# GNN adjacency layer: bias-vector and update-weight load queues, early x-plus-bias on VectorE, PSUM placement of the heavy-row source features, and the ScalarE tail schedule

A Trainium2 kernel in raw Bass, reviewed for correctness before it was run.

## The reference

~~~python
import numpy as np
import jax
import jax.numpy as jnp
def _softmax(x, axis=-1):
    return jax.nn.softmax(x, axis=axis)
def _gelu(x):
    return jax.nn.gelu(x, approximate=True)
def _silu(x):
    return jax.nn.silu(x)
def _sigmoid(x):
    return jax.nn.sigmoid(x)
def _layernorm(x, axis=-1, eps=1e-05):
    m = jnp.mean(x, axis=axis, keepdims=True)
    v = jnp.var(x, axis=axis, keepdims=True)
    return (x - m) / jnp.sqrt(v + eps)
def _scatter_add(tgt, idx, src, axis=0):
    return tgt.at[idx].add(src)
def _segment_sum(src, seg, n):
    return jax.ops.segment_sum(src, seg, n)
kernel_name = 'mk_adj_resnorm_d1_adj_r2_6d6bda'
def setup_inputs(seed: int=0):
    np.random.seed(seed)
    _w = jnp.asarray
    def _rec_inputs():
        import jax
        import jax.numpy as jnp
        _gk = jax.random.key(seed)
        x = -0.003407 + 1.001 * jax.random.normal(jax.random.fold_in(_gk, 1), (1354, 128), jnp.float32)
        _w = (1.0 + jnp.arange(1354, dtype=jnp.float32)) ** (-0.5)
        _w = _w / _w.mean()
        _pij = jnp.clip(0.0014771 * _w[:, None] * _w[None, :], 0.0, 1.0)
        _a = jax.random.uniform(jax.random.fold_in(_gk, 2), (1354, 1354)) < _pij
        _a = jnp.logical_or(_a, jnp.swapaxes(_a, -1, -2))
        _a = jnp.logical_or(_a, jnp.eye(1354, dtype=bool))
        _af = _a.astype(jnp.float32)
        _af = _af * jax.random.uniform(jax.random.fold_in(_gk, 3), (1354, 1354), jnp.float32, 0.05, 1)
        adj = _af
        return (x, adj)
    x, adj = _rec_inputs()
    def _L0_gnn_setup():
        import jax, jax.numpy as jnp
        import numpy as np
        LN_EPS = 1e-05
        key = jax.random.key(seed)
        ks = jax.random.split(key, 6)
        N, D = (512, 128)
        return {'node_feats': jax.random.normal(ks[0], (N, D), dtype=jnp.float32), 'adj': jax.random.uniform(ks[1], (N, N), dtype=jnp.float32), 'msg_w': jax.random.normal(ks[2], (D, 2 * D), dtype=jnp.float32) * 0.05, 'msg_b': jax.random.normal(ks[3], (D,), dtype=jnp.float32) * 0.05, 'upd_w': jax.random.normal(ks[4], (D, 2 * D), dtype=jnp.float32) * 0.05, 'upd_b': jax.random.normal(ks[5], (D,), dtype=jnp.float32) * 0.05, 'ln_w': jnp.ones((D,), dtype=jnp.float32), 'ln_b': jnp.zeros((D,), dtype=jnp.float32)}
    _L0_gnn_all = _L0_gnn_setup()
    _L0_gnn_in = {k: v for k, v in _L0_gnn_all.items() if k in ('msg_w', 'msg_b', 'upd_w', 'upd_b', 'ln_w', 'ln_b')}
    del _L0_gnn_all
    return {'x': x, 'adj': adj, 'L0_gnn_msg_w': _L0_gnn_in['msg_w'], 'L0_gnn_msg_b': _L0_gnn_in['msg_b'], 'L0_gnn_upd_w': _L0_gnn_in['upd_w'], 'L0_gnn_upd_b': _L0_gnn_in['upd_b'], 'L0_gnn_ln_w': _L0_gnn_in['ln_w'], 'L0_gnn_ln_b': _L0_gnn_in['ln_b']}
def reference(x, adj, L0_gnn_msg_w, L0_gnn_msg_b, L0_gnn_upd_w, L0_gnn_upd_b, L0_gnn_ln_w, L0_gnn_ln_b):
    import jax
    import jax.numpy as jnp
    def _L0_gnn_ref(node_feats, adj, msg_w, msg_b, upd_w, upd_b, ln_w, ln_b):
        import jax, jax.numpy as jnp
        import numpy as np
        LN_EPS = 1e-05
        D = node_feats.shape[-1]
        s = node_feats @ msg_w[:, :D].T
        d = node_feats @ msg_w[:, D:].T
        messages = jax.nn.gelu(s[:, None, :] + d[None, :, :] + msg_b, approximate=False)
        aggregated = jnp.einsum('ijd,ij->id', messages, adj)
        combined = jnp.concatenate([node_feats, aggregated], axis=-1)
        new_feats = combined @ upd_w.T + upd_b
        h = jax.nn.gelu(new_feats, approximate=False) + node_feats
        mu = jnp.mean(h, axis=-1, keepdims=True)
        var = jnp.var(h, axis=-1, keepdims=True)
        return (h - mu) / jnp.sqrt(var + LN_EPS) * ln_w + ln_b
    x = _layernorm(x + _L0_gnn_ref(x, adj, L0_gnn_msg_w, L0_gnn_msg_b, L0_gnn_upd_w, L0_gnn_upd_b, L0_gnn_ln_w, L0_gnn_ln_b), axis=-1)
    return x
_drawn_inputs = setup_inputs
def setup_inputs(seed=0):
    import zlib
    import numpy as np
    out = dict(_drawn_inputs(seed))
    spreads = {'L0_gnn_ln_w': (1.0, 0.2), 'L0_gnn_ln_b': (0.0, 0.1)}
    factors = {'L0_gnn_msg_b': 3.884, 'L0_gnn_upd_b': 2.909}
    for name, (base, spread) in spreads.items():
        noise = np.random.default_rng([zlib.crc32(name.encode()), seed]).standard_normal(out[name].shape)
        drawn = base * np.exp(spread * noise) if base else spread * noise
        out[name] = jnp.asarray(drawn.astype(out[name].dtype))
    for name, factor in factors.items():
        out[name] = (out[name] * factor).astype(out[name].dtype)
    return out
~~~

## The kernel before

This version passed the check below.

Parts that the change does not touch are left out, as marked.

~~~python
from contextlib import ExitStack
import numpy as np
import concourse.bass as bass
from concourse import mybir
F32 = mybir.dt.float32
BF16 = mybir.dt.bfloat16
F16 = mybir.dt.float16
I32 = mybir.dt.int32
U32 = mybir.dt.uint32
ALU = mybir.AluOpType
ACT = mybir.ActivationFunctionType
AX = mybir.AxisListType
P = 128
BANK = 512
SLOTS = 8
LN_EPS = 1e-5
def layer(nc, x, adj, msg_w, msg_b, upd_w, upd_b, ln_w, ln_b, out):
    N, D = x.shape
    TILES = -(-N // P)
    FULL = N // P
    TAIL = N - FULL * P
    NP = TILES * P
    SEGS_OF_TILE = [4, 2] + [1] * (TILES - 2)
    TILE_OF_SEG = [t for t in range(TILES) for _ in range(SEGS_OF_TILE[t])]
    SEGS = len(TILE_OF_SEG)
    FIRST_SEG = [TILE_OF_SEG.index(t) for t in range(TILES)]
    SPLIT_TILES = 2
    NC = -(-N // 4) * 4
    BANKS = -(-NP // BANK)
    TPB = BANK // P
    THIRDS = [(0, -(-N // 3)), (-(-N // 3), 2 * -(-N // 3)), (2 * -(-N // 3), N)]
    STREAMS = 3
    CHUNK = 32
    MAX_CHUNKS = -(-N // CHUNK)
    SLOTS_OF_SEG = [7 if t == 1 or t >= TILES - 3 else SLOTS for t in TILE_OF_SEG]
    FIRST_SLOT = [sum(SLOTS_OF_SEG[:seg]) for seg in range(SEGS + 1)]
    CUT = {SEGS_OF_TILE[0]: 4, SEGS - 1: 5}
    PIECES = [(seg, lo, hi) for seg in range(SEGS)
              for lo, hi in (((0, CUT[seg]), (CUT[seg], SLOTS_OF_SEG[seg])) if seg in CUT else ((0, SLOTS_OF_SEG[seg]),))]
    SEG_END = [max(p for p in range(len(PIECES)) if PIECES[p][0] == seg) + 1 for seg in range(SEGS)]
    LANDED = [16 * sum(b - a for _, a, b in PIECES[p % STREAMS:p + 1:STREAMS]) for p in range(len(PIECES))]
    assert FIRST_SLOT[SEGS] * P <= TILES * NC
    HEAVY_AT = SEG_END[SEGS_OF_TILE[0]] - 1
    FILLED_BY_V = (2, 3)
    EARLY = 2
    GROUPS = [(0, 4), (4, 7), (7, 9), (9, 11)]
    assert max(b - a for a, b in GROUPS) <= TPB
    GROUP_END = [SEG_END[FIRST_SEG[b - 1] + SEGS_OF_TILE[b - 1] - 1] for _, b in GROUPS]
    with ExitStack() as ctx:
        def sb(name, shape, dt):
            return ctx.enter_context(nc.sbuf_tensor(name, shape, dt))
        def pb(name, shape):
            return ctx.enter_context(nc.psum_tensor(name, shape, F32))
        def sem(name):
            return ctx.enter_context(nc.semaphore(name))
        xt = sb("xt", [P, TILES, D], F32)
        xT = sb("xT", [P, NP], F32)
        wm = sb("wm", [P, 2 * D], F32)
        wu = sb("wu", [P, 2 * D], F32)
        wT = sb("wT", [P, 4, D], F32)
        msgb_bc = sb("msgb_bc", [P, D], F32)
# ... lines 62 to 122 left out
        rstd = sb("rstd", [P, TILES], F32)
        aggp = pb("aggp", [P, BANKS * BANK])
        work_ps = pb("work_ps", [P, 4 * BANK])
        small = pb("small", [P, BANK])
        def work(k):
            return work_ps[:, k * BANK:(k + 1) * BANK]
        def new_bank(k):
            return work((k + 3) % 4)
        table = nc.dram_tensor("d_table", (NP, D), F32, kind="Internal").ap()
        passed = sem("passed")
        x_pad = sem("x_pad")
        adj_pad = sem("adj_pad")
        consts = sem("consts")
        masks = sem("masks")
        x_in = [sem(f"x_in{k}") for k in range(BANKS)]
        xtail_in = sem("xtail_in")
        wm_in = sem("wm_in")
        wu_in = sem("wu_in")
        vec_in = sem("vec_in")
        adj_head = [sem(f"adj_head{t}") for t in range(SPLIT_TILES)]
        adj_in = [sem(f"adj_in{u}") for u in range(STREAMS)]
        xT_ps, wT_ps, d_ps, s_ps, dT_ps = (sem(n) for n in ("xT_ps", "wT_ps", "d_ps", "s_ps", "dT_ps"))
        wT_ready, d_ready, s_ready, dT_ready = (sem(n) for n in ("wT_ready", "d_ready", "s_ready", "dT_ready"))
        xT_ready = [sem(f"xT_ready{k}") for k in range(BANKS)]
        table_out = sem("table_out")
        xb_done = sem("xb_done")
        sel_half = sem("sel_half")
        starts_ready = sem("starts_ready")
        top_done = sem("top_done")
        found = sem("found")
# ... lines 153 to 195 left out
        stored = sem("stored")
        block = ctx.enter_context(nc.Block())
        PREP_STEPS, SPLIT_STEPS = 5, 5
        @block.sync
        def _(sp):
            for k in range(BANKS):
                a, b = k * TPB, min((k + 1) * TPB, FULL)
                sp.dma_start(xt[:, a:b, :], x[a * P:b * P, :].rearrange("(t p) d -> p t d", p=P)).then_inc(x_in[k], 16)
            sp.wait_ge(x_pad, 1)
            sp.dma_start(xt[0:TAIL, FULL, :], x[FULL * P:N, :]).then_inc(xtail_in, 16)
            for t in range(SPLIT_TILES):
                sp.dma_start(adj_sb[:, t, 0:N], adj[t * P:(t + 1) * P, :]).then_inc(adj_head[t], 16)
            for row, vec in ((msgb_bc, msg_b), (lnw_bc, ln_w), (lnb_bc, ln_b)):
                sp.dma_start(row[:, :], vec.partition_broadcast(P)).then_inc(vec_in, 16)
            sp.dma_start(updb[:, :], upd_b.partition_broadcast(1)).then_inc(vec_in, 16)
            for k in range(BANKS):
                sp.wait_ge(d_ready, k + 1)
                a, b = k * TPB, min((k + 1) * TPB, TILES)
                sp.dma_start(table[a * P:b * P, :].rearrange("(t p) d -> p t d", p=P),
                             d_rows[:, a:b, :]).then_inc(table_out, 16)
            for u in range(STREAMS):
                t = SPLIT_TILES + u
                sp.dma_start(adj_sb[:, t, 0:N], adj[t * P:(t + 1) * P, :]).then_inc(adj_in[u], 16)
            with sp.Fori(1, 2) as i:
                for u in range(STREAMS):
                    t = i * STREAMS + SPLIT_TILES + u
                    sp.wait_ge(adj_in[u], i * 16)
                    sp.dma_start(adj_sb[:, bass.ds(t, 1), 0:N].rearrange("p o n -> p (o n)"),
                                 adj[bass.ds(t * P, P), :]).then_inc(adj_in[u], 16)
            for u in range(STREAMS):
                t = SPLIT_TILES + 2 * STREAMS + u
                rows = min(P, N - t * P)
                sp.wait_ge(adj_in[u], 32)
                if rows < P:
                    sp.wait_ge(adj_pad, 2)
                sp.dma_start(adj_sb[0:rows, t, 0:N], adj[t * P:t * P + rows, :]).then_inc(adj_in[u], 16)
            n_out = 0
            for k, (a, b) in enumerate(GROUPS):
                sp.wait_ge(out_ready, k + 1)
                f = min(b, FULL)
                if a < f:
# ... lines 237 to 239 left out
                if b > FULL:
                    sp.dma_start(out[FULL * P:N, :], y[0:TAIL, FULL, :]).then_inc(stored, 16)
                    n_out += 1
            sp.wait_ge(stored, 16 * n_out)
        @block.gpsimd
        def _(pool):
            pool.iota(ids[:, :], [[P, TILES]], base=1, channel_multiplier=1,
                      allow_small_or_imprecise_dtypes=True).then_inc(consts, 1)
            for a, b in ((0, P), (P, NP)):
                pool.iota(iota1[:, a:b], [[1, b - a]], base=a + 1, channel_multiplier=0,
                          allow_small_or_imprecise_dtypes=True).then_inc(consts, 1)
            pool.wait_ge(table_out, 16 * BANKS)
            def gather(first, last):
                for p in range(first, last):
# ... lines 254 to 262 left out
                    for k in range(lo, hi):
                        n = seg * SLOTS + k
                        pool.indirect_dma_start(g[:, FIRST_SLOT[seg] + k, :], None, table,
                                                bass.IndirectOffsetOnAxis(top_j[:, n:n + 1], 0),
                                                compute_op=ALU.add).then_inc(g_in[u], 16)
            gather(0, HEAVY_AT)
            pool.wait_ge(chunks_ready, 1)
            chunks = pool.value_load(counts[0:1, 0:1], min_val=1, max_val=MAX_CHUNKS)
            with pool.Fori(0, chunks) as c:
                pool.wait_ge(row_ix_ready, c + 1)
                pool.sem_inc(passed, 1)
                pool.indirect_dma_start(arow[:, :], None, adj,
                                        bass.IndirectOffsetOnAxis(row_ix[:, 0:1], 0)).then_inc(arow_in, 16)
            gather(HEAVY_AT, len(PIECES))
        @block.scalar
        def _(act):
            act.dma_start(wm[:, :], msg_w).then_inc(wm_in, 16)
            act.dma_start(wu[:, :], upd_w).then_inc(wu_in, 16)
            for k in range(0, BANKS, 2):
                w = min(BANK, NP - k * BANK)
                act.wait_ge(xT_ps, k + 1)
                nc.scalar.copy(xT[:, k * BANK:k * BANK + w], work(k)[:, 0:w]).then_inc(xT_ready[k], 1)
            for k in range(BANKS):
                a, b = k * TPB, min((k + 1) * TPB, TILES)
                act.wait_ge(d_ps, k + 1)
                nc.scalar.copy(d_rows[:, a:b, :].rearrange("p t d -> p (t d)"),
                               aggp[:, a * P:b * P]).then_inc(d_ready, 1)
            act.preload_act_table(ACT.Gelu)
            def prefill(first, last):
                for seg in range(first, last):
                    t = TILE_OF_SEG[seg]
                    act.wait_ge(s_ready, t // TPB + 1)
                    nc.scalar.copy(g[:, FIRST_SLOT[seg]:FIRST_SLOT[seg + 1], :], s_rows[:, t, :].unsqueeze(1).broadcast_to(
                        [P, SLOTS_OF_SEG[seg], D])).then_inc(prefilled, 1)
            scratch = [msg[:, 0, :], msg[:, 1, :], y[:, :, :].rearrange("p t d -> p (t d)")[:, 0:N]]
# ... lines 298 to 312 left out
            with act.Fori(0, (TILES - SPLIT_TILES) // STREAMS) as i:
                for u in range(STREAMS + 1):
# ... lines 315 to 324 left out
                    if u > 0:
                        act.wait_ge(abs_done, t)
                        act.sem_inc(passed, 1)
                        nc.scalar.activation(scratch[u - 1], scratch[u - 1], ACT.Sign,
                                             accum_out=nnz[:, bass.ds(t - 1, 1)]).then_inc(nnz_ready, 1)
            def slots(first, last):
                for p in range(first, last):
                    seg, lo, hi = PIECES[p]
                    act.wait_ge(g_in[p % STREAMS], LANDED[p])
                    gs = g[:, FIRST_SLOT[seg] + lo:FIRST_SLOT[seg] + hi, :].rearrange("p k d -> p (k d)")
                    nc.scalar.activation(gs, gs, ACT.Gelu).then_inc(gelu_done, 1)
            def prepare(c):
                act.wait_ge(sTh_ps, c + 1)
                nc.scalar.copy(sTh[:, :], small[:, P:P + CHUNK]).then_inc(sTh_ready, 1)
            def heavy_rows():
                chunks = act.value_load(counts[0:1, 0:1], min_val=1, max_val=MAX_CHUNKS)
                with act.Fori(0, chunks) as c:
                    second = slice(CHUNK, 2 * CHUNK)
                    act.wait_ge(parts_ready, c * SPLIT_STEPS + 2)
                    nc.scalar.copy(part[second, :], arow[second, :]).then_inc(part1_ready, 1)
                    act.wait_ge(sTh_ready, c + 1)
                    act.sem_inc(passed, 1)
                    pairs = act.value_load(counts[0:1, 1:2], min_val=1, max_val=CHUNK // 2)
                    with act.Fori(0, pairs) as q:
                        for e in range(2):
                            r = q * 2 + e
                            act.wait_ge(third_used[2], c * CHUNK + r + 1)
                            act.sem_inc(passed, 1)
                            nc.scalar.activation(msg[:, e, :], dT[:, 0:N], ACT.Gelu,
                                                 bias=sTh[:, bass.ds(r, 1)]).then_inc(msg_ready, 1)
                    with act.If(c + 1 < chunks):
                        prepare(c + 1)
                    act.end_ifs()
            def sums(k):
                a, b = GROUPS[k]
                act.wait_ge(summed, GROUP_END[k])
                nc.scalar.copy(aggS[:, a * P:b * P], aggp[:, a * P:b * P]).then_inc(aggS_ready, 1)
            def update(k):
                a, b = GROUPS[k]
                act.wait_ge(new_ps, k + 1)
                nc.scalar.activation(h[:, a:b, :].rearrange("p t d -> p (t d)"), new_bank(k)[:, 0:(b - a) * P],
                                     ACT.Gelu).then_inc(act_done, 1)
            def root(n):
                a, b = GROUPS[n // 2]
                act.wait_ge(var_ready, n + 1)
                nc.scalar.activation(sd[:, a:b], mv[:, a:b, 1], ACT.Sqrt, bias=eps[:, 0:1]).then_inc(sd_ready, 1)
            prefill(FIRST_SEG[1], FIRST_SEG[1] + 3)
            slots(0, EARLY)
            prefill(FIRST_SEG[1] + 3, SEGS)
            prepare(0)
            act.wait_ge(nnz_ready, TILES)
            act.wait_ge(dT_ready, BANKS)
            act.wait_ge(masks, 9)
            act.wait_ge(chunks_ready, 1)
            slots(EARLY, HEAVY_AT)
            heavy_rows()
            slots(HEAVY_AT, GROUP_END[0] + 2)
            sums(0)
            update(0)
            slots(GROUP_END[0] + 2, GROUP_END[1])
            act.preload_act_table(ACT.Sqrt)
            root(0)
            sums(1)
            root(1)
            act.preload_act_table(ACT.Gelu)
            update(1)
            slots(GROUP_END[1], GROUP_END[2])
            act.preload_act_table(ACT.Sqrt)
            root(2)
            sums(2)
            root(3)
            act.preload_act_table(ACT.Gelu)
            update(2)
            slots(GROUP_END[2], GROUP_END[2] + 1)
            act.preload_act_table(ACT.Sqrt)
            root(4)
            act.preload_act_table(ACT.Gelu)
            slots(GROUP_END[2] + 1, GROUP_END[2] + 2)
            act.preload_act_table(ACT.Sqrt)
            root(5)
            act.preload_act_table(ACT.Gelu)
            slots(GROUP_END[2] + 2, GROUP_END[3])
            sums(3)
            update(3)
            act.preload_act_table(ACT.Sqrt)
            root(6)
            root(7)
        @block.vector
        def _(v):
            v.memset(xt[TAIL // 32 * 32:P, FULL, :], 0.0).then_inc(x_pad, 1)
            v.memset(adj_sb[:, :, N:NC], 0.0).then_inc(adj_pad, 1)
            v.memset(adj_sb[TAIL // 32 * 32:P, FULL, 0:N], 0.0).then_inc(adj_pad, 1)
            v.wait_ge(consts, 2)
            q1 = iota1[:, 0:P]
# ... lines 419 to 422 left out
            v.memset(ones32[:, :], 1.0).then_inc(masks, 1)
            v.memset(ones_row[:, :], 1.0).then_inc(masks, 1)
            v.memset(eps[:, :], LN_EPS).then_inc(masks, 1)
            v.memset(zerob[:, :], 0.0).then_inc(masks, 1)
            v.tensor_scalar(chunk_start[:, :], iota1[0:1, 0:MAX_CHUNKS], -1.0, float(CHUNK), ALU.add, ALU.mult)\
             .then_inc(starts_ready, 1)
            v.tensor_scalar(pair_start[:, :], iota1[0:1, 0:CHUNK // 2], -1.0, 2.0, ALU.add, ALU.mult)\
             .then_inc(starts_ready, 1)
            v.wait_ge(masks, 2)
            v.tensor_tensor(sel[:, :], identb[:, 0:CHUNK], identb[:, CHUNK:2 * CHUNK], ALU.add).then_inc(sel_half, 1)
            v.wait_ge(sel_half, 1)
            v.tensor_tensor(sel[:, :], sel[:, :], identb[:, 2 * CHUNK:3 * CHUNK], ALU.add).then_inc(masks, 1)
            v.wait_ge(wT_ps, 1)
            v.tensor_copy(wT[:, 0:2, :].rearrange("p a d -> p (a d)"), work(3)[:, 0:2 * P]).then_inc(wT_ready, 1)
            v.wait_ge(xT_ps, 2)
            v.tensor_copy(xT[:, BANK:2 * BANK], work(1)).then_inc(xT_ready[1], 1)
            n_found = 0
            def segment(seg):
                t = TILE_OF_SEG[seg]
                parts, q = SEGS_OF_TILE[t], seg - FIRST_SEG[t]
                if parts == 1:
                    return adj_sb[:, t, :], 1, 0
                return adj_sb[:, t, :].rearrange("p (n q) -> p q n", q=parts)[:, q, :], parts, q
            def largest(seg):
                t = TILE_OF_SEG[seg]
                turn, u = divmod(t - SPLIT_TILES, STREAMS)
                if t < SPLIT_TILES:
                    v.wait_ge(adj_head[t], 16)
                else:
                    v.wait_ge(adj_in[u], 16 * (turn + 1))
                if t == FULL:
                    v.wait_ge(adj_pad, 2)
                v.max(top_w[:, seg, :], segment(seg)[0]).then_inc(top_done, 1)
            def columns(seg):
# ... lines 457 to 459 left out
                v.wait_ge(top_done, seg + 1)
                ins = v.max_index(tj, top_w[:, seg, :], weights)
                if step == 1:
                    ins.then_inc(idx_ready, 1)
                else:
                    n_found += 1
                    ins.then_inc(found, 1)
                    v.wait_ge(found, n_found)
                    v.tensor_scalar(tj, tj, float(step), float(first), ALU.mult, ALU.add).then_inc(idx_ready, 1)
            v.wait_ge(adj_pad, 1)
            largest(0)
            for seg in range(SEGS):
                if seg + 1 < SEGS:
                    largest(seg + 1)
                columns(seg)
                k = seg - 2
                if 0 <= k < BANKS:
                    a, b = k * TPB, min((k + 1) * TPB, TILES)
                    if k == 0:
                        v.wait_ge(vec_in, 64)
                    v.wait_ge(s_ps, k + 1)
                    v.tensor_tensor(s_rows[:, a:b, :],
                                    work(k)[:, 0:(b - a) * P].rearrange("p (t d) -> p t d", d=D),
                                    msgb_bc[:, :].unsqueeze(1).broadcast_to([P, b - a, D]),
                                    ALU.add).then_inc(s_ready, 1)
                if k == BANKS:
                    v.wait_ge(wT_ps, 2)
                    v.tensor_copy(wT[:, 2:4, :].rearrange("p a d -> p (a d)"),
                                  work(3)[:, 2 * P:4 * P]).then_inc(wT_ready, 1)
                if k == BANKS:
                    v.wait_ge(s_ready, 1)
                    for n in FILLED_BY_V:
                        v.tensor_copy(g[:, FIRST_SLOT[n]:FIRST_SLOT[n + 1], :], s_rows[:, TILE_OF_SEG[n], :].unsqueeze(1).broadcast_to(
                            [P, SLOTS_OF_SEG[n], D])).then_inc(prefilled_v, 1)
            v.wait_ge(idx_ready, SEGS)
            for seg in range(SEGS):
                if SLOTS_OF_SEG[seg] < SLOTS:
                    v.memset(top_w[:, seg, SLOTS_OF_SEG[seg]:SLOTS], 0.0).then_inc(cleared, 1)
            n_list = 0
            def link(ins):
                nonlocal n_list
                n_list += 1
                ins.then_inc(list_step, 1)
                v.wait_ge(list_step, n_list)
            v.wait_ge(cleared, sum(k < SLOTS for k in SLOTS_OF_SEG))
            link(v.tensor_scalar(held[:, :, :], top_w[:, :, :], 0.0, None, ALU.is_gt))
            for t in range(SPLIT_TILES):
                a, b = FIRST_SEG[t], FIRST_SEG[t] + SEGS_OF_TILE[t]
                v.tensor_reduce(n_held[:, t:t + 1], held[:, a:b, :].rearrange("p s k -> p (s k)"),
                                AX.X, ALU.add).then_inc(list_step, 1)
                n_list += 1
            link(v.tensor_reduce(n_held[:, SPLIT_TILES:TILES], held[:, FIRST_SEG[SPLIT_TILES]:SEGS, :],
# ... lines 512 to 528 left out
            link(v.tensor_tensor(place[:, :], upto[:, :], total, ALU.subtract))
            v.tensor_reduce(n_chunks[:, :], over[:, :], AX.X, ALU.add).then_inc(list_step, 1)
            n_list += 1
            link(v.scalar_tensor_tensor(place[:, :], place[:, :], 1.0, within, ALU.add, ALU.add))
            v.tensor_scalar(counts[0:1, 0:1], n_chunks[:, :], 1.0, None, ALU.max).then_inc(chunks_ready, 1)
            link(v.tensor_tensor(place[:, :], place[:, :], heavy[:, :], ALU.mult))
            v.wait_ge(s_ready, BANKS)
            v.wait_ge(consts, 3)
            for k in range(3):
                v.sem_inc(third_used[k], 2)
            def prepare(c):
# ... lines 540 to 546 left out
                v.tensor_tensor(picked[:, :, :], pick[:, :, :],
                                ids[:, :].unsqueeze(2).broadcast_to([P, TILES, CHUNK]), ALU.mult).then_inc(chunk_step, 1)
                v.wait_ge(chunk_step, base + 2)
                v.tensor_reduce(id_sum[:, :], picked[:, :, :].rearrange("p t q -> p q t"),
                                AX.X, ALU.add).then_inc(id_summed, 1)
                v.wait_ge(id_summed, c + 1)
                v.tensor_copy(id_rep[:, :, :], id_sum[:, :].unsqueeze(1).broadcast_to(
                    [P, P // CHUNK, CHUNK])).then_inc(id_rep_ready, 1)
                v.tensor_scalar(place[:, :], place[:, :], -float(CHUNK), None, ALU.add).then_inc(chunk_step, 1)
                v.tensor_scalar(pair_in[:, :], pair_start[:, :], left[0:1, 0:1], None, ALU.is_lt).then_inc(pair_step, 1)
                v.wait_ge(pair_step, c * 3 + 1)
                v.tensor_scalar(left[:, :], left[:, :], -float(CHUNK), None, ALU.add).then_inc(pair_step, 1)
                v.tensor_reduce(pairs_f[:, :], pair_in[:, :], AX.X, ALU.add).then_inc(pair_step, 1)
                v.wait_ge(pair_step, c * 3 + 3)
                v.tensor_scalar(counts[0:1, 1:2], pairs_f[:, :], 1.0, None, ALU.max).then_inc(chunk_step, 1)
                v.wait_ge(ids_ps, c + 1)
                v.tensor_copy(row_id[:, :], small[:, 40:41]).then_inc(chunk_step, 1)
                v.tensor_scalar(row_ix[:, :], small[:, 40:41], -1.0, 0.0, ALU.add, ALU.max).then_inc(row_ix_ready, 1)
            def heavy_rows():
                chunks = v.value_load(counts[0:1, 0:1], min_val=1, max_val=MAX_CHUNKS)
                with v.Fori(0, chunks) as c:
# ... lines 568 to 594 left out
                    for k in range(3):
                        v.wait_ge(third_used[k], c * CHUNK + pairs * 2 + 2)
                    v.tensor_tensor(sum3[:, 0, :], sum3[:, 0, :], sum3[:, 1, :], ALU.add).then_inc(two_summed, 1)
                    v.wait_ge(two_summed, c + 1)
                    v.tensor_tensor(aggh[:, :, :], sum3[:, 0:1, :].broadcast_to([P, P // CHUNK, CHUNK]),
                                    sum3[:, 2:3, :].broadcast_to([P, P // CHUNK, CHUNK]), ALU.add).then_inc(aggh_ready, 1)
                    v.wait_ge(agghT_ps, c + 1)
                    sums = small[:, 2 * P:3 * P]
                    v.tensor_copy(agg_part[:, :], sums).then_inc(agg_split, 1)
                    v.wait_ge(agg_split, c * 4 + 1)
                    v.tensor_tensor(agghT[:, :], sums, agg_part[:, :], ALU.subtract).then_inc(agg_split, 1)
                    v.wait_ge(agg_split, c * 4 + 2)
                    v.tensor_copy(agg_part[two, :], agghT[two, :]).then_inc(agg_split, 1)
# ... lines 608 to 621 left out
            n_fin = 0
            def flink(ins, wait=True):
                nonlocal n_fin
                n_fin += 1
                ins.then_inc(fin_step, 1)
                if wait:
                    v.wait_ge(fin_step, n_fin)
            def moments(src, a, b):
                for t in range(a, b):
                    flink(v.bn_stats(stats[:, t, :], src[:, t, :]), wait=t == b - 1)
                for t in range(a, b):
                    ins = v.bn_aggr(mv[:, t, :], stats[:, t, :])
                    if t < b - 1:
                        flink(ins, wait=False)
                ins.then_inc(var_ready, 1)
            def inverse(a, b, n):
                v.wait_ge(sd_ready, n + 1)
                flink(v.reciprocal(rstd[:, a:b], sd[:, a:b]))
            def norms(k):
# ... lines 641 to 645 left out
                for t in range(a, b):
                    flink(v.scalar_tensor_tensor(y[:, t, :], h[:, t, :], mv[:, t, 0:1], lnw_bc[:, :],
                                                 ALU.subtract, ALU.mult), wait=False)
                inverse(a, b, 2 * k)
                for t in range(a, b):
                    flink(v.scalar_tensor_tensor(y[:, t, :], y[:, t, :], rstd[:, t:t + 1], xb[:, t, :],
                                                 ALU.mult, ALU.add), wait=t == b - 1)
                moments(y, a, b)
                v.wait_ge(var_ready, 2 * k + 2)
                inverse(a, b, 2 * k + 1)
                for t in range(a, b):
                    flink(v.tensor_scalar(y[:, t, :], y[:, t, :], mv[:, t, 0:1], rstd[:, t:t + 1],
                                          ALU.subtract, ALU.mult), wait=t == b - 1)
                v.nop().then_inc(out_ready, 1)
            prepare(0)
            tw = top_w[:, FIRST_SEG[SPLIT_TILES]:SEGS, :]
            link(v.tensor_tensor(tw, tw, light[:, SPLIT_TILES:TILES].unsqueeze(2).broadcast_to(
                [P, TILES - SPLIT_TILES, SLOTS]), ALU.mult))
            v.wait_ge(chunks_ready, 1)
            diags(0, EARLY)
            v.tensor_tensor(xb[:, :, :], xt[:, :, :], lnb_bc[:, :].unsqueeze(1).broadcast_to([P, TILES, D]),
                            ALU.add).then_inc(xb_done, 1)
            heavy_rows()
            diags(EARLY, SEGS)
            v.wait_ge(xb_done, 1)
            for k in range(len(GROUPS)):
                norms(k)
        @block.tensor
        def _(pe):
            pe.wait_ge(masks, 1)
            def transpose_w(n):
                src = (wm, wu)[n]
                pe.wait_ge((wm_in, wu_in)[n], 16)
                for m in range(2):
                    ins = pe.transpose(work(3)[:, (2 * n + m) * P:(2 * n + m + 1) * P], src[:, m * D:(m + 1) * D],
                                       ident[:, :])
                ins.then_inc(wT_ps, 1)
            def transpose_x(k):
                a, b = k * TPB, min((k + 1) * TPB, TILES)
                pe.wait_ge(x_in[k], 16)
                if b > FULL:
                    pe.wait_ge(xtail_in, 16)
                for t in range(a, b):
                    ins = pe.transpose(work(k)[:, (t - a) * P:(t - a + 1) * P], xt[:, t, :], ident[:, :])
                ins.then_inc(xT_ps, 1)
            def features(n, k, dst, done):
                pe.wait_ge(wT_ready, 1)
                pe.wait_ge(xT_ready[k], 1)
                a, b = k * TPB, min((k + 1) * TPB, TILES)
                for t in range(a, b):
                    ins = pe.matmul(dst[:, (t - a) * P:(t - a + 1) * P], xT[:, t * P:(t + 1) * P], wT[:, n, :],
                                    start=True, stop=True)
                ins.then_inc(done, 1)
            transpose_x(0)
            transpose_w(0)
# ... lines 701 to 705 left out
            for k in range(BANKS):
                features(0, k, work(k), s_ps)
            for k in range(BANKS):
                w = min(BANK, NP - k * BANK)
                pe.wait_ge(d_ready, k + 1)
                pe.matmul(aggp[:, k * BANK:k * BANK + w], wT[:, 1, :], xT[:, k * BANK:k * BANK + w],
                          start=True, stop=True).then_inc(dT_ps, 1)
            pe.wait_ge(masks, 9)
            for k in range(BANKS):
                pe.wait_ge(dT_ready, k + 1)
                ins = pe.matmul(aggp[:, k * BANK:(k + 1) * BANK], zerob[0:1, 0:P], zerob[0:1, :],
                                start=True, stop=False, skip_group_check=True)
            ins.then_inc(agg_ready, 1)
            def new_start(k):
                a, b = GROUPS[k]
                if k >= 4:
                    pe.wait_ge(act_done, k - 3)
                pe.matmul(new_bank(k)[:, 0:(b - a) * P], ones_row[0:1, :],
                          updb[0:1, :].unsqueeze(1).broadcast_to([1, b - a, D]),
                          start=True, stop=False, skip_group_check=True)
                for t in range(a, b):
                    pe.matmul(new_bank(k)[:, (t - a) * P:(t - a + 1) * P], xT[:, t * P:(t + 1) * P], wT[:, 2, :],
                              start=False, stop=False, skip_group_check=True)
            pe.wait_ge(wT_ready, 2)
            pe.wait_ge(vec_in, 64)
            new_start(0)
            pe.wait_ge(heavy_ready, 1)
            pe.matmul(small[:, 0:TILES], below[:, :], heavy[:, :], start=True, stop=True)
            pe.matmul(small[:, 16:16 + TILES], ones16[:, :], heavy[:, :], start=True, stop=True)\
              .then_inc(places_ps, 1)
            pe.wait_ge(s_ready, BANKS)
            def prepare(c):
                pe.wait_ge(id_rep_ready, c + 1)
                pe.matmul(small[:, 40:41], id_rep[:, :, :].rearrange("p a q -> p (a q)"),
                          ones32[:, 0:1], start=True, stop=True).then_inc(ids_ps, 1)
                pe.wait_ge(row_ix_ready, c + 1)
                for t in range(TILES):
                    ins = pe.matmul(small[:, P:P + CHUNK], s_rows[:, t, :], pick[:, t, :],
                                    start=(t == 0), stop=(t == TILES - 1))
                ins.then_inc(sTh_ps, 1)
            def heavy_rows():
                pe.wait_ge(chunks_ready, 1)
                chunks = pe.value_load(counts[0:1, 0:1], min_val=1, max_val=MAX_CHUNKS)
                with pe.Fori(0, chunks) as c:
                    pe.wait_ge(parts_ready, c * SPLIT_STEPS + SPLIT_STEPS)
                    pe.sem_inc(passed, 1)
                    pairs = pe.value_load(counts[0:1, 1:2], min_val=1, max_val=CHUNK // 2)
                    with pe.Fori(0, pairs) as q:
                        for e in range(2):
                            r = q * 2 + e
                            for k, (lo, hi) in enumerate(THIRDS):
                                pe.wait_ge(third_used[k], c * CHUNK + r + 2)
                                pe.matmul(work(k)[:, 0:hi - lo], sel[:, bass.ds(r, 1)].broadcast_to([P, P]),
                                          part[:, lo:hi], start=True, stop=True).then_inc(row_ps[k], 1)
                    pe.wait_ge(aggh_ready, c + 1)
                    pe.transpose(small[:, 2 * P:3 * P], aggh[:, :, :].rearrange("p a q -> p (a q)"),
                                 ident[:, :]).then_inc(agghT_ps, 1)
                    pe.wait_ge(agghT_ready, c + 1)
                    pe.wait_ge(spread_ready, c + 1)
                    for k in range(BANKS):
                        w = min(BANK, NP - k * BANK)
                        ins = pe.matmul(aggp[:, k * BANK:k * BANK + w], agg_part[0:3 * CHUNK, :],
                                        spread[0:3 * CHUNK, k * BANK:k * BANK + w],
                                        start=False, stop=False, skip_group_check=True)
                    ins.then_inc(agg_ready, 1)
                    with pe.If(c + 1 < chunks):
                        prepare(c + 1)
                    pe.end_ifs()
            def slots(first, last):
                for p in range(first, last):
                    seg, lo, hi = PIECES[p]
# ... lines 777 to 779 left out
                    for k in range(lo, hi):
                        ins = pe.matmul(aggp[:, t * P:(t + 1) * P], g[:, FIRST_SLOT[seg] + k, :], diag[:, FIRST_SLOT[seg] + k, :],
                                        start=False, stop=(k == hi - 1), skip_group_check=True)
                    ins.then_inc(summed, 1)
            def new_end(k):
                pe.wait_ge(aggS_ready, k + 1)
                a, b = GROUPS[k]
                for t in range(a, b):
                    ins = pe.matmul(new_bank(k)[:, (t - a) * P:(t - a + 1) * P], aggS[:, t * P:(t + 1) * P], wT[:, 3, :],
                                    start=False, stop=True, skip_group_check=True)
                ins.then_inc(new_ps, 1)
            prepare(0)
            slots(0, EARLY)
# ... lines 793 to 803 left out
_INS = ['x', 'adj', 'L0_gnn_msg_w', 'L0_gnn_msg_b', 'L0_gnn_upd_w', 'L0_gnn_upd_b', 'L0_gnn_ln_w', 'L0_gnn_ln_b']
def kernel(**inputs):
# ... lines 806 to 809 left out
    for name in _INS:
        a = np.ascontiguousarray(inputs[name])
        arrays[f"in_{name}_dram"] = a
        args.append(nc.dram_tensor(f"in_{name}_dram", a.shape, mybir.dt.from_np(a.dtype), kind="ExternalInput").ap())
    shape = inputs["x"].shape
    out = nc.dram_tensor("out_0_dram", shape, F32, kind="ExternalOutput").ap()
# ... lines 816 to 819 left out
~~~

## The change

The change shortens several waits in a hand-synchronised message-passing layer. `upd_w` moves to the sync queue and `ln_b` to the scalar queue with its own semaphore, so VectorE can form `xb = x + ln_b` bank by bank during the prologue instead of just before the heavy rows. The heavy-row source features are accumulated in `work(0)` rather than in `small`, so TensorE no longer waits for VectorE to read the row ids. On ScalarE one more GELU piece runs ahead of the second group, and the Sqrt/Gelu table switches are grouped so that one round trip disappears.

~~~diff
--- before.py
+++ after.py
@@ -33,9 +33,9 @@
     CHUNK = 32
     MAX_CHUNKS = -(-N // CHUNK)
     SLOTS_OF_SEG = [7 if t == 1 or t >= TILES - 3 else SLOTS for t in TILE_OF_SEG]
     FIRST_SLOT = [sum(SLOTS_OF_SEG[:seg]) for seg in range(SEGS + 1)]
-    CUT = {SEGS_OF_TILE[0]: 4, SEGS - 1: 5}
+    CUT = {SEGS_OF_TILE[0]: 5, SEGS - 1: 5}
     PIECES = [(seg, lo, hi) for seg in range(SEGS)
               for lo, hi in (((0, CUT[seg]), (CUT[seg], SLOTS_OF_SEG[seg])) if seg in CUT else ((0, SLOTS_OF_SEG[seg]),))]
     SEG_END = [max(p for p in range(len(PIECES)) if PIECES[p][0] == seg) + 1 for seg in range(SEGS)]
     LANDED = [16 * sum(b - a for _, a, b in PIECES[p % STREAMS:p + 1:STREAMS]) for p in range(len(PIECES))]
@@ -136,8 +136,9 @@
         masks = sem("masks")
         x_in = [sem(f"x_in{k}") for k in range(BANKS)]
         xtail_in = sem("xtail_in")
         wm_in = sem("wm_in")
+        lnb_in = sem("lnb_in")
         wu_in = sem("wu_in")
         vec_in = sem("vec_in")
         adj_head = [sem(f"adj_head{t}") for t in range(SPLIT_TILES)]
         adj_in = [sem(f"adj_in{u}") for u in range(STREAMS)]
@@ -204,9 +205,10 @@
             sp.wait_ge(x_pad, 1)
             sp.dma_start(xt[0:TAIL, FULL, :], x[FULL * P:N, :]).then_inc(xtail_in, 16)
             for t in range(SPLIT_TILES):
                 sp.dma_start(adj_sb[:, t, 0:N], adj[t * P:(t + 1) * P, :]).then_inc(adj_head[t], 16)
-            for row, vec in ((msgb_bc, msg_b), (lnw_bc, ln_w), (lnb_bc, ln_b)):
+            sp.dma_start(wu[:, :], upd_w).then_inc(wu_in, 16)
+            for row, vec in ((msgb_bc, msg_b), (lnw_bc, ln_w)):
                 sp.dma_start(row[:, :], vec.partition_broadcast(P)).then_inc(vec_in, 16)
             sp.dma_start(updb[:, :], upd_b.partition_broadcast(1)).then_inc(vec_in, 16)
             for k in range(BANKS):
                 sp.wait_ge(d_ready, k + 1)
@@ -276,9 +278,9 @@
             gather(HEAVY_AT, len(PIECES))
         @block.scalar
         def _(act):
             act.dma_start(wm[:, :], msg_w).then_inc(wm_in, 16)
-            act.dma_start(wu[:, :], upd_w).then_inc(wu_in, 16)
+            act.dma_start(lnb_bc[:, :], ln_b.partition_broadcast(P)).then_inc(lnb_in, 16)
             for k in range(0, BANKS, 2):
                 w = min(BANK, NP - k * BANK)
                 act.wait_ge(xT_ps, k + 1)
                 nc.scalar.copy(xT[:, k * BANK:k * BANK + w], work(k)[:, 0:w]).then_inc(xT_ready[k], 1)
@@ -334,9 +336,9 @@
                     gs = g[:, FIRST_SLOT[seg] + lo:FIRST_SLOT[seg] + hi, :].rearrange("p k d -> p (k d)")
                     nc.scalar.activation(gs, gs, ACT.Gelu).then_inc(gelu_done, 1)
             def prepare(c):
                 act.wait_ge(sTh_ps, c + 1)
-                nc.scalar.copy(sTh[:, :], small[:, P:P + CHUNK]).then_inc(sTh_ready, 1)
+                nc.scalar.copy(sTh[:, :], work(0)[:, 0:CHUNK]).then_inc(sTh_ready, 1)
             def heavy_rows():
                 chunks = act.value_load(counts[0:1, 0:1], min_val=1, max_val=MAX_CHUNKS)
                 with act.Fori(0, chunks) as c:
                     second = slice(CHUNK, 2 * CHUNK)
@@ -380,31 +382,28 @@
             heavy_rows()
             slots(HEAVY_AT, GROUP_END[0] + 2)
             sums(0)
             update(0)
-            slots(GROUP_END[0] + 2, GROUP_END[1])
+            slots(GROUP_END[0] + 2, GROUP_END[1] + 1)
             act.preload_act_table(ACT.Sqrt)
             root(0)
             sums(1)
             root(1)
             act.preload_act_table(ACT.Gelu)
             update(1)
-            slots(GROUP_END[1], GROUP_END[2])
+            slots(GROUP_END[1] + 1, GROUP_END[2])
             act.preload_act_table(ACT.Sqrt)
             root(2)
-            sums(2)
             root(3)
             act.preload_act_table(ACT.Gelu)
+            sums(2)
             update(2)
             slots(GROUP_END[2], GROUP_END[2] + 1)
             act.preload_act_table(ACT.Sqrt)
             root(4)
-            act.preload_act_table(ACT.Gelu)
-            slots(GROUP_END[2] + 1, GROUP_END[2] + 2)
-            act.preload_act_table(ACT.Sqrt)
             root(5)
             act.preload_act_table(ACT.Gelu)
-            slots(GROUP_END[2] + 2, GROUP_END[3])
+            slots(GROUP_END[2] + 1, GROUP_END[3])
             sums(3)
             update(3)
             act.preload_act_table(ACT.Sqrt)
             root(6)
@@ -431,12 +430,23 @@
             v.wait_ge(masks, 2)
             v.tensor_tensor(sel[:, :], identb[:, 0:CHUNK], identb[:, CHUNK:2 * CHUNK], ALU.add).then_inc(sel_half, 1)
             v.wait_ge(sel_half, 1)
             v.tensor_tensor(sel[:, :], sel[:, :], identb[:, 2 * CHUNK:3 * CHUNK], ALU.add).then_inc(masks, 1)
+            def x_plus_b(k):
+                a, b = k * TPB, min((k + 1) * TPB, TILES)
+                v.wait_ge(x_in[k], 16)
+                if b > FULL:
+                    v.wait_ge(xtail_in, 16)
+                v.tensor_tensor(xb[:, a:b, :], xt[:, a:b, :], lnb_bc[:, :].unsqueeze(1).broadcast_to([P, b - a, D]),
+                                ALU.add).then_inc(xb_done, 1)
+            v.wait_ge(lnb_in, 16)
+            x_plus_b(0)
             v.wait_ge(wT_ps, 1)
             v.tensor_copy(wT[:, 0:2, :].rearrange("p a d -> p (a d)"), work(3)[:, 0:2 * P]).then_inc(wT_ready, 1)
+            x_plus_b(1)
             v.wait_ge(xT_ps, 2)
             v.tensor_copy(xT[:, BANK:2 * BANK], work(1)).then_inc(xT_ready[1], 1)
+            x_plus_b(2)
             n_found = 0
             def segment(seg):
                 t = TILE_OF_SEG[seg]
                 parts, q = SEGS_OF_TILE[t], seg - FIRST_SEG[t]
@@ -475,9 +485,9 @@
                 k = seg - 2
                 if 0 <= k < BANKS:
                     a, b = k * TPB, min((k + 1) * TPB, TILES)
                     if k == 0:
-                        v.wait_ge(vec_in, 64)
+                        v.wait_ge(vec_in, 48)
                     v.wait_ge(s_ps, k + 1)
                     v.tensor_tensor(s_rows[:, a:b, :],
                                     work(k)[:, 0:(b - a) * P].rearrange("p (t d) -> p t d", d=D),
                                     msgb_bc[:, :].unsqueeze(1).broadcast_to([P, b - a, D]),
@@ -662,13 +672,11 @@
             link(v.tensor_tensor(tw, tw, light[:, SPLIT_TILES:TILES].unsqueeze(2).broadcast_to(
                 [P, TILES - SPLIT_TILES, SLOTS]), ALU.mult))
             v.wait_ge(chunks_ready, 1)
             diags(0, EARLY)
-            v.tensor_tensor(xb[:, :, :], xt[:, :, :], lnb_bc[:, :].unsqueeze(1).broadcast_to([P, TILES, D]),
-                            ALU.add).then_inc(xb_done, 1)
             heavy_rows()
             diags(EARLY, SEGS)
-            v.wait_ge(xb_done, 1)
+            v.wait_ge(xb_done, BANKS)
             for k in range(len(GROUPS)):
                 norms(k)
         @block.tensor
         def _(pe):
@@ -726,9 +734,9 @@
                 for t in range(a, b):
                     pe.matmul(new_bank(k)[:, (t - a) * P:(t - a + 1) * P], xT[:, t * P:(t + 1) * P], wT[:, 2, :],
                               start=False, stop=False, skip_group_check=True)
             pe.wait_ge(wT_ready, 2)
-            pe.wait_ge(vec_in, 64)
+            pe.wait_ge(vec_in, 48)
             new_start(0)
             pe.wait_ge(heavy_ready, 1)
             pe.matmul(small[:, 0:TILES], below[:, :], heavy[:, :], start=True, stop=True)
             pe.matmul(small[:, 16:16 + TILES], ones16[:, :], heavy[:, :], start=True, stop=True)\
@@ -737,17 +745,17 @@
             def prepare(c):
                 pe.wait_ge(id_rep_ready, c + 1)
                 pe.matmul(small[:, 40:41], id_rep[:, :, :].rearrange("p a q -> p (a q)"),
                           ones32[:, 0:1], start=True, stop=True).then_inc(ids_ps, 1)
-                pe.wait_ge(row_ix_ready, c + 1)
                 for t in range(TILES):
-                    ins = pe.matmul(small[:, P:P + CHUNK], s_rows[:, t, :], pick[:, t, :],
+                    ins = pe.matmul(work(0)[:, 0:CHUNK], s_rows[:, t, :], pick[:, t, :],
                                     start=(t == 0), stop=(t == TILES - 1))
                 ins.then_inc(sTh_ps, 1)
             def heavy_rows():
                 pe.wait_ge(chunks_ready, 1)
                 chunks = pe.value_load(counts[0:1, 0:1], min_val=1, max_val=MAX_CHUNKS)
                 with pe.Fori(0, chunks) as c:
+                    pe.wait_ge(sTh_ready, c + 1)
                     pe.wait_ge(parts_ready, c * SPLIT_STEPS + SPLIT_STEPS)
                     pe.sem_inc(passed, 1)
                     pairs = pe.value_load(counts[0:1, 1:2], min_val=1, max_val=CHUNK // 2)
                     with pe.Fori(0, pairs) as q:
~~~

## The check

The check is the build for the chip, then a run in the instruction-level simulator with its race detector on. The run must end, and the outputs must be finite and agree with the reference within bounds. The ways it can end:

A. it passes
B. a data race: two accesses to the same memory (SBUF, PSUM or DRAM) that nothing orders, a PSUM bank conflict among them
C. a semaphore race: a wait that different increments can meet, or an increment or clear that is not ordered with a wait and can change what the wait sees
D. deadlock or hang: instructions wait on each other for ever, whether the build finds the cycle, the simulator stops, or the run times out
E. NaN or inf turns up in an output or on the way
F. wrong values: finite, but they differ from the reference by more than the check allows
G. a read of memory that was never written or still holds another tile's data, or an access out of bounds
H. the build refuses the kernel: no space, an operand or instruction that the hardware rules do not allow, or a check of the builder such as low-precision accumulation
I. the chip stops the program with an error

## The review, before the run

Numbers used: TILES=11, SEGS=15, BANKS=3, 17 pieces. SEG_END gives GROUP_END = 9, 12, 14, 17 and HEAVY_AT = 5. The new cut splits segment 4 as 5+2 slots. The piece count is unchanged and `LANDED` is derived from `PIECES`.

**sTh in `work(0)`, first chunk.** Earlier readers of that bank are the xT copy and the `s_rows` add. TensorE passes `pe.wait_ge(s_ready, BANKS)` before `prepare(0)`, so both are finished. ScalarE reads after `sTh_ps`. The first row product into `work(0)` now follows the new `pe.wait_ge(sTh_ready, c + 1)`.

**sTh in `work(0)`, later chunks.** `prepare(c+1)` follows `pe.wait_ge(aggh_ready, c + 1)`. VectorE posts that only after waiting for all three `third_used[k]`, so its reads of `work(0)` are over. `new_start(1)`, which also owns `work(0)`, must come after the heavy rows. The accumulation starts at t == 0 with no other open group in that bank; `new_start(0)` holds `work(3)`.

**Removed `row_ix_ready` wait.**
- It kept TensorE out of `small` while VectorE read column 40. The next TensorE write to `small` is the `aggh` transpose, behind `aggh_ready`, later on VectorE.
- `pick` is written before `id_rep`, so `id_rep_ready` covers it.
- The wait also ordered ScalarE's load of `counts[0:1, 1:2]` through `sTh_ready`. That path is gone, because VectorE writes this count after `id_rep`. What remains is `act.wait_ge(parts_ready, c * SPLIT_STEPS + 2)` earlier in the same trip. VectorE can split the row only after the gather, and Pool gathers only after `row_ix_ready`, so the order holds as long as that wait holds back ScalarE's later load.
- TensorE loads the count after `parts_ready` reaches 5 per chunk.

**ScalarE tail, bank conflict.** Piece 12 is tile 7, aggp columns 896–1023, in bank 1. `sums(1)` reads tiles 4–6, columns 512–895, also bank 1. GELU of piece 12 now precedes `sums(1)`, so `gelu_done` alone no longer separates TensorE's write from that read.

TensorE's own order closes it. In the passing version ScalarE ran `update(1)`, which needs `new_ps` 2, before GELU of piece 12. TensorE therefore had to run `new_end(1)` before piece 12 or the kernel would have hung. `new_end(1)` waits for `aggS_ready` 2, which is `sums(1)` completing. TensorE's order is unchanged.

`sums(2)` shares bank 2 with tile 9, piece 14, whose GELU still comes after it. `sums(0)` reads bank 0 while the pieces ahead of it are in bank 1.

**ScalarE tail, deadlock.** ScalarE's `slots` waits only on gathers. `root(3)` needs `norms(1)`, which needs `update(1)`. `root(5)` needs `sd_ready` 5 from `root(4)`. Neither needs `sums(2)` or piece 15. Before each `update`, ScalarE has done at least as many pieces as before.

**Loads.** `vec_in` now gets 3 × 16 = 48, and both visible waits say 48. `lnb_in` gets 16 and VectorE waits for 16. `wu` goes out on sync after only the `x_pad` wait, and its reader waits on `wu_in`.

**`xb`.** Each piece waits for its `x_in[k]`, and the last also for `xtail_in`. Padded rows come from the memset, ordered through `x_pad` and the tail DMA. There are three increments against `xb_done` BANKS. An alias of `xb` is the remaining question. It must live through the heavy rows, and the old placement had no wait on `table_out`.

**Waits against increments.** `sTh_ready` has one producer and rises once per chunk, so value c+1 is unambiguous. TensorE waits at the top of trip c, after ScalarE's `prepare(c)`, which depends only on the previous trip.

**Numerics.** The arithmetic is the same, only placed differently.

**Least trusted place.** ScalarE's load of `counts[0:1, 1:2]`, now ordered only through the earlier `parts_ready` wait.

Chances: A 86%, B 6%, C 1%, D 3%, E 0.5%, F 1%, G 1.5%, H 0.5%, I 0.5%.

Forecast: A.

## The result

The version passed the check.

## Which parts matter

Each of these was run through the same check:

- the change without its part at lines 208 to 280 (from `for row, vec in ((msgb_bc, msg_b), (lnw_bc, ln_w), (lnb_bc, ln_b)):`) of the kernel before: deadlocked ("DeadlockException: Deadlock detected! / simulate(): machine quiescent with 17 timeline(s) still parked — deadlock: /   core 0 I-109: parked on SemWait { wait: SyncWait { sync_type: semaphore, id: 130, ant_name: Some("table_out"), wait_mode: sem_ge_imm, wait_value: Some(48), wait_reg: None }, receive_overhead_ns: 8 }")
- the change without its part at lines 401 to 439 (from `act.preload_act_table(ACT.Gelu)`) of the kernel before: deadlocked ("DeadlockException: Deadlock detected! / simulate(): machine quiescent with 29 timeline(s) still parked — deadlock: /   core 0 I-1186: parked on SemWait { wait: SyncWait { sync_type: semaphore, id: 131, ant_name: Some("xb_done"), wait_mode: sem_ge_imm, wait_value: Some(3), wait_reg: None }, receive_overhead_ns: 11 }")
- the change without its part at lines 479 to 670 (from `v.wait_ge(vec_in, 64)`) of the kernel before: deadlocked ("DeadlockException: Deadlock detected! / simulate(): machine quiescent with 22 timeline(s) still parked — deadlock: /   core 0 I-111: parked on SemWait { wait: SyncWait { sync_type: semaphore, id: 173, ant_name: Some("prefilled"), wait_mode: sem_ge_imm, wait_value: Some(1), wait_reg: None }, receive_overhead_ns: 8 }")

## Why

The version passed. The risky places are held by the following lines. Three were tried by leaving a part out; the rest is reading, marked "not run" where a slip is described.

**`ln_b` and `xb`.** VectorE waits `v.wait_ge(lnb_in, 16)`, and ScalarE's queue gives exactly 16.
- *Loads put back as before:* nothing raises `lnb_in`. VectorE stops there, ahead of its first `wT_ready` increment. TensorE's `features` waits on `wT_ready`, ScalarE's `d_rows` copies wait on `d_ps`, and the sync queue waits on `d_ready` before it writes the table. Pool is parked on `table_out` at 48, the line the tool printed. The printed wait is the far end of the chain.
- *`x_plus_b` removed, and the later half of the ScalarE reorder put back with it:* this run parked on `xb_done` at 3. The waiter is VectorE at `v.wait_ge(xb_done, BANKS)`. The three increments belong earlier in VectorE's own code and are absent.

**`vec_in`.** The loop now loads two rows and `updb` makes three, so the count is 48. The run that restored `v.wait_ge(vec_in, 64)`, together with the old `xb` add and its wait for 1, stopped VectorE in the segment loop before the first `s_ready`. ScalarE's `prefill` waits on `s_ready`, and the printed wait was for `prefilled` at 1.

**`work(0)` for the source features.** `pe.wait_ge(s_ready, BANKS)` puts `prepare(0)` behind VectorE's reads of that bank. `pe.wait_ge(aggh_ready, c + 1)` puts `prepare(c + 1)` behind the `third_used` waits. `pe.wait_ge(sTh_ready, c + 1)` keeps the row products off the bank until ScalarE has copied.
- Dropping `row_ix_ready` while staying in `small` would have let TensorE write the bank from which VectorE reads column 40 (not run).
- Choosing `work(3)` would have put a `start=True` matmul into the bank where `new_start(0)` is open. The Trainium skill's PSUM page says such a matmul clears the bank's written-bits in the quadrants it writes, so `new_end(0)` would have overwritten the open sum in the columns that this matmul did not write, and added to the wrong values in those it did, without an error (not run).

**`counts[0:1, 1:2]` on ScalarE.** VectorE writes it in `prepare` before `row_ix`. Pool gathers after `row_ix_ready`, and the row can be split only after that. ScalarE waits on `parts_ready` earlier in the same trip than its load.

**The GELU piece moved ahead of `sums(1)`.** Piece 12 is tile 7, in the same 512-column bank as tiles 4 to 6. TensorE's order is unchanged. In the old ScalarE order, `update(1)` stood before GELU of piece 12 and needs `new_ps` at 2, so TensorE had to place `new_end(1)` before piece 12. `new_end(1)` waits for `aggS_ready` at 2, which is `sums(1)` finished. Had TensorE taken piece 12 first, its matmuls and ScalarE's copy could have met in one bank (not run).

**`sums(2)` after `root(3)`.** `root(3)` needs the second group's norms, which need `update(1)` and `root(2)`, both issued earlier; it does not need `sums(2)`.

**Not settled.**
- No run isolates the bank move, the dropped `row_ix_ready` wait, the new `CUT` or either half of the ScalarE reorder; the second run put back the later half but stopped before reaching it.
- The second run still got VectorE past `heavy_rows()` to its `xb_done` wait, but never into the norms.
- How many chunks the inputs produce is not shown, so the trips after the first rest on reading.
- TensorE's final schedule is in lines left out, so its order is inferred from the old version having passed.

## On a chip

The result shown gives no timing, so whether the moved loads and the saved table switches make the kernel faster is open; nothing shown measures it. The Trainium skill's PSUM page says that two engines meeting in one bank and quadrant raise an error and can corrupt data on silicon, so the `sums(1)` and piece 12 separation is the place to watch on a chip run.

## The review in hindsight

The forecast was right. The step that decided it was not stopping at "`gelu_done` alone no longer separates TensorE's write from that read" but deriving TensorE's order from the old ScalarE order, where `update(1)` stood before piece 12. The counts 48, 16 and `BANKS` were also worked out, and each of the three left-out runs hung with one side of such a pair restored.

There are two small gaps. The review says that neither `root(3)` nor `root(5)` needs `sums(2)`; `root(5)` does, through `update(2)` and the third group's norms, but `sums(2)` stands before it in both orders. For `sums(2)` the review considered only bank 2, yet tiles 7 and 8 span columns 896 to 1151, so it reads bank 1 as well. No later piece writes bank 1, so the conclusion stands, but that half was not stated.

The place named least trusted, ScalarE's load of `counts[0:1, 1:2]`, held through the `parts_ready` wait.

## What to carry to other kernels

When a load moves to another queue with its own semaphore, recount both semaphores and every wait on them: each of the three runs with one side of a semaphore pair put back (`lnb_in`, `vec_in`, and `xb_done` for the moved add) hung, and the printed wait was sometimes several engines away from the missing increment. When a PSUM result moves to another bank, list that bank's earlier readers, its next writer and any accumulation group still open in it. When work moves ahead on one engine, check the order on the engine that consumes it.
